# A change to a kernel

A Trainium2 kernel in raw Bass. Each change is traced through the code before it is run; then its result is given, and at the end why.

## The inputs

From the reference program:

~~~python
kernel_name = 'mk_decoder_postln_d4_seqx_r8_480f0d'
~~~

The reference program's inputs, by name, type and shape:

~~~text
x: float32 [8, 256, 256]
ctx_2048: float32 [8, 64, 256]
mask_BxS2_bk0: bool [8, 64]
L0_attn_W_qkv: float32 [768, 256]
L0_attn_b_qkv: float32 [768]
L0_attn_W_out: float32 [256, 256]
L0_attn_b_out: float32 [256]
L0_xattn_Wq: float32 [256, 256]
L0_xattn_bq: float32 [256]
L0_xattn_Wkv: float32 [256, 512]
L0_xattn_bkv: float32 [512]
L0_xattn_Wp: float32 [256, 256]
L0_xattn_bp: float32 [256]
L0_ffn_w1: float32 [704, 256]
L0_ffn_w2: float32 [704, 256]
L0_ffn_w3: float32 [256, 704]
L1_attn_w_qkv: float32 [5120, 256]
L1_attn_w_o: float32 [256, 2048]
L1_attn_q_norm_w: float32 [128]
L1_attn_q_norm_b: float32 [128]
L1_attn_k_norm_w: float32 [128]
L1_attn_k_norm_b: float32 [128]
L1_xattn_wq: float32 [256, 256]
L1_xattn_bq: float32 [256]
L1_xattn_wkv: float32 [512, 256]
L1_xattn_bkv: float32 [512]
L1_xattn_wp: float32 [256, 256]
L1_xattn_bp: float32 [256]
L1_ffn_w1: float32 [1024, 256]
L1_ffn_g1: float32 [256]
L1_ffn_w2: float32 [1024, 256]
L1_ffn_g2: float32 [256]
L1_ffn_w3: float32 [256, 1024]
L1_ffn_g3: float32 [1024]
L2_attn_Wq: float32 [256, 256]
L2_attn_Wk: float32 [256, 256]
L2_attn_Wv: float32 [256, 256]
L2_attn_Wo: float32 [256, 256]
L2_attn_rms_w: float32 [256]
L2_xattn_Wq: float32 [256, 256]
L2_xattn_Wg: float32 [256, 256]
L2_xattn_bg: float32 [256]
L2_xattn_Wkv: float32 [512, 256]
L2_xattn_Wo: float32 [256, 256]
L2_ffn_gate_w: float32 [1024, 256]
L2_ffn_gate_b: float32 [1024]
L2_ffn_val_w: float32 [1024, 256]
L2_ffn_val_b: float32 [1024]
L2_ffn_out_w: float32 [256, 1024]
L2_ffn_out_b: float32 [256]
L3_attn_Wq: float32 [256, 4096]
L3_attn_Wk: float32 [256, 512]
L3_attn_Wv: float32 [256, 512]
L3_attn_Wo: float32 [4096, 256]
L3_attn_q_norm_w: float32 [128]
L3_attn_k_norm_w: float32 [128]
L3_ffn_w_gate: float32 [1024, 256]
L3_ffn_w_up: float32 [1024, 256]
L3_ffn_w_down: float32 [256, 1024]
~~~

## The kernel

This version passes the check below. Parts that the changes do not touch are left out, as marked.

~~~python
from contextlib import ExitStack
import numpy as np
import concourse.bass as bass
from concourse import mybir
P = 128
SEQS = 8
TOK = 256
TT = TOK // P
DM = 256
KC = DM // P
CTX = 64
HEADS = 16
DH = DM // HEADS
PAD = 32
PCH = HEADS * PAD // P
# ... lines 16 to 28 left out
AX = mybir.AxisListType
BLOBS = [
# ... lines 31 to 54 left out
class Views(dict):
    def __init__(self, tile, entries):
        at = 0
# ... lines 58 to 66 left out
class Counted:
    def __init__(self, eng, own):
        self.eng, self.own, self.count = eng, own, {}
    def __call__(self, ins, sem=None, free=False):
        sem = self.own if sem is None else sem
        ins.then_inc(sem, 1)
        self.count[id(sem)] = self.count.get(id(sem), 0) + 1
        if not free:
            self.eng.wait_ge(sem, self.count[id(sem)])
class Core:
    def __init__(self, nc, ctx):
# ... lines 78 to 81 left out
        self.X = self.sb("X", [P, (SEQS + 2) * TT, DM])
        self.const = self.sb("const", [P, width(CONSTS)])
        self.k = Views(self.const, CONSTS)
        self.idb = self.sb("idb", [P, P], BF16)
# ... lines 86 to 96 left out
        self.oT = self.sb("oT", [P, KC, TOK])
# ... lines 98 to 101 left out
        self.ps = ctx.enter_context(nc.psum_tensor("ps", [P, 8, 512], F32))
        self.loaded = [ctx.enter_context(nc.semaphore(f"loaded_{name}")) for name, _ in BLOBS]
    def sb(self, name, shape, dt=F32):
        return self.ctx.enter_context(self.nc.sbuf_tensor("s_" + name, shape, dt))
    def bank(self, n, dt=F32):
        b = self.ps[:, n, :]
        return b if dt is F32 else b.bitcast(dt)
class Sublayer:
    def __init__(self, core, n):
        self.core, self.nc = core, core.nc
# ... lines 112 to 116 left out
        (self.x_copied, self.xT_made, self.xT_ready, self.y_made, self.var_ready, self.rstd_ready,
         self.vec_step, self.on_ready, self.oT_made, self.oT_ready, self.y_read) = self.sem(
# ... lines 119 to 124 left out
    def sb(self, name, shape, dt=F32):
        return self.ctx.enter_context(self.nc.sbuf_tensor(f"{self.tag}_{name}", shape, dt))
    def sem(self, *names):
        new = [self.ctx.enter_context(self.nc.semaphore(f"{self.tag}_{name}")) for name in names]
        self.sems += new
        return new
# ... lines 131 to 139 left out
    def pe_turn_x(self, pe, bank=0, t=0):
# ... lines 141 to 147 left out
    def act_xT(self, a, bank=0, t=0):
        c = self.core
        a.wait_ge(self.xT_made, t + 1)
        a.copy(c.XT[:], c.bank(bank).rearrange("p (k t) -> p k t", k=KC)).then_inc(self.xT_ready, 1)
# ... lines 152 to 162 left out
    def pe_project_on(self, pe, w, bank=1, t=0, tiles=range(TT)):
# ... lines 164 to 170 left out
    def act_oT(self, a, turn_bank=2, t=0):
        c = self.core
        a.wait_ge(self.oT_made, t + 1)
        a.copy(c.oT[:], c.bank(turn_bank).rearrange("p (k t) -> p k t", k=KC)).then_inc(self.oT_ready, 1)
    def vec_norm(self, v, i, bank, bias=None, apart=False):
# ... lines 176 to 198 left out
    def vec_norm_scale(self, v, at, t=0):
# ... lines 200 to 205 left out
    def vec_add_y(self, v, at, bank, bias, t=0):
# ... lines 207 to 248 left out
        last = pe.matmul(out, lhs(k), rhs(k), start=(k == 0), stop=(k == n - 1))
    return last
def causal_scores(pe, c, bank, q, k, K=slice(0, P)):
# ... lines 252 to 255 left out
        last = pe.matmul(out[:, j * P:(j + 1) * P], c.idb[:], c.causal[:], start=False, stop=True)
# ... lines 257 to 261 left out
def sublayer_l0_attn(core, n, prefetch):
    nc, c = core.nc, core
    PAIRS = HEADS // 2
    U = SEQS * PAIRS
# ... lines 266 to 281 left out
    with Sublayer(core, n) as S:
        w = S.w
        qT = S.sb("qT", [P, 2, 2, KC, TOK])
        kT = S.sb("kT", [P, 2, KC, TOK])
# ... lines 286 to 289 left out
        nmx = S.sb("negmax", [P, 4, TT, 2])
        ri = S.sb("rsums", [P, TT, HEADS])
        Xb = c.Xc
        (xb_ready, side_made, side_act, side_vec, scores_made, max_ready, exp_ready, turned, first_ready, second_ready,
         o_made, o_ready) = S.sem("xb_ready", "side_made", "side_act", "side_vec", "scores_made", "max_ready", "exp_ready",
# ... lines 295 to 300 left out
        def pe_side(pe, x):
            what, i = x
            m = number[x]
            if m:
                pe.wait_ge(side_act, act_through(steps[m - 1]))
                pe.wait_ge(side_vec, vec_through(steps[m - 1]))
# ... lines 307 to 310 left out
            elif what in ("Q", "K"):
                at = 0 if what == "Q" else KC
# ... lines 313 to 332 left out
            last.then_inc(side_made, 1)
        def act_side(a, x):
# ... lines 335 to 337 left out
            a.wait_ge(side_made, number[x] + 1)
# ... lines 339 to 345 left out
            last.then_inc(side_act, 1)
        def vec_side(v, x):
# ... lines 348 to 351 left out
            e.wait_ge(side_made, number[x] + 1)
# ... lines 353 to 370 left out
        with nc.Block() as block:
# ... lines 372 to 375 left out
            def _(pe):
                def scores(p):
                    i, m, ch, e = quad(p)
                    if p % PAIRS == 0:
                        pe.wait_ge(side_act, act_through(("K", i)))
                        pe.wait_ge(side_vec, vec_through(("Q", i)))
                    if p >= 2:
                        pe.wait_ge(exp_ready, p - 1)
# ... lines 384 to 392 left out
                    last.then_inc(scores_made, 1)
                def turn(p):
                    pe.wait_ge(exp_ready, p + 1)
                    if p:
                        pe.wait_ge(first_ready, p)
                        pe.wait_ge(second_ready, p)
                    for x in range(2):
                        last = turn_probs(pe, c.bank(4 + x), pr[:, p % 4, x, :], c.k["ident"])
                    last.then_inc(turned, 1)
                def values(q):
# ... lines 403 to 405 left out
                    if m == 0:
                        pe.wait_ge(side_vec, vec_through(("V", i)))
# ... lines 408 to 414 left out
                    last.then_inc(o_made, 1)
# ... lines 416 to 428 left out
            def _(a):
                def exps(p):
                    a.wait_ge(max_ready, p + 1)
                    if p >= 4:
                        a.wait_ge(turned, p - 3)
# ... lines 434 to 438 left out
                    last.then_inc(exp_ready, 1)
                def take_first(p):
                    a.wait_ge(turned, p + 1)
                    if p >= 4:
                        a.wait_ge(o_made, p // 2 - 1)
                    a.copy(prT[:, p // 2 % 2, 2 * (p % 2), :], c.bank(4)[:, 0:3 * P]).then_inc(first_ready, 1)
                def take_out(q):
                    a.wait_ge(o_made, q + 1)
                    a.copy(OT[:, q // 4 % 2, q % 4, :], c.bank(6)[:, 0:TOK]).then_inc(o_ready, 1)
# ... lines 448 to 460 left out
            def _(eng):
                v = Counted(eng, S.vec_step)
                def maxima(p):
                    eng.wait_ge(scores_made, p + 1)
                    s = c.ps[:, 2 * (p % 2):2 * (p % 2) + 2, :]
                    v(eng.tensor_reduce(nmx[:, p % 4, 0, :], s[:, :, 0:P], AX.X, ALU.max, negate=True), free=True)
                    v(eng.tensor_reduce(nmx[:, p % 4, 1, :], s[:, :, P:3 * P], AX.X, ALU.max, negate=True), max_ready, free=True)
                def take_second(p):
                    eng.wait_ge(turned, p + 1)
                    if p >= 4:
                        eng.wait_ge(o_made, p // 2 - 1)
# ... lines 472 to 474 left out
                for b in range(2):
                    for j in range(TT):
                        v(eng.memset(heads_of(V[:, b, j, :])[:, :, DH:DH + 1], 1.0), free=True)
                for x in steps[:4]:
                    vec_side(v, x)
                for s in SLOTS:
# ... lines 481 to 486 left out
                    i = s // PAIRS - 1
                    if s % PAIRS == 7 and i >= 0:
                        S.vec_norm_scale(v, i + 1, i)
            @block.gpsimd
            def _(g):
                g.wait_ge(S.loaded, 16)
                for i in range(SEQS):
                    if i:
                        g.wait_ge(side_vec, vec_through(("Y", i - 1)))
# ... lines 496 to 501 left out
def quantize_heads(v, x, am, sc, inv, tmp):
    e = v.eng
    v(e.tensor_reduce(am, heads_of(x), AX.X, ALU.max, apply_absolute_value=True))
    v(e.tensor_scalar(sc, am, 1.0 / 127.0, 1e-8, ALU.mult, ALU.max))
    v(e.reciprocal(inv, sc))
    v(e.tensor_tensor(heads_of(tmp), heads_of(x), spread(inv, DH), ALU.mult))
    v(e.tensor_scalar(tmp, tmp, MAGIC, MAGIC, ALU.add, ALU.subtract))
def sublayer_l0_cross(core, n, prefetch):
    nc, c = core.nc, core
    KEYS = SEQS * CTX
    KT = KEYS // P
    ROWS = 4 * DH
    QCH = HEADS * ROWS // P
    PAIRS = TT * HEADS // 2
# ... lines 516 to 522 stand in the diff
    for s in SLOTS:
        if s % PAIRS in STEP_AT:
            what, ahead = STEP_AT[s % PAIRS]
            i = s // PAIRS + ahead
            if 0 <= i < SEQS:
                step_at[s] = (what, i)
                steps.append((what, i))
    number = {x: m for m, x in enumerate(steps)}
    BY_ACT, BY_VEC = ("X", "T0", "T1", "oT"), ("Q", "Y")
    def act_through(x):
# ... lines 533 to 548 stand in the diff
        ks = S.sb("kscale", [P, 2, HEADS])
        rq = S.sb("rq", [P, TT, HEADS * ROWS], BF16)
        kT = S.sb("kT", [P, QCH, KEYS], BF16)
        qT = S.sb("qT", [P, 2, QCH, TOK], BF16)
        vT = S.sb("vT", [P, KC, KEYS])
        V = S.sb("V", [P, KT, DM], BF16)
# ... lines 555 to 571 stand in the diff
        K_TURN_BANK = (6, 0, 6, 1)
        def parts(j):
            return rq[:, j, :].rearrange("p (h r d) -> p r h d", h=HEADS, r=4)
        def turn_rows(pe, bank, j):
            for ch in range(QCH):
                last = pe.transpose(c.bank(bank, BF16)[:, ch * P:(ch + 1) * P], rq[:, j, ch * P:(ch + 1) * P], c.idb[:])
            return last
        def rows_of(bank):
            return c.bank(bank, BF16).rearrange("p (c t) -> p c t", c=QCH)
        def place(p):
            b, r = p // PAIRS, p % PAIRS
            return b, r // (PAIRS // TT), r % (PAIRS // TT)
        def pe_side(pe, x):
            what, i = x
            m = number[x]
            if m:
                pe.wait_ge(side_act, act_through(steps[m - 1]))
                pe.wait_ge(side_vec, vec_through(steps[m - 1]))
# ... lines 590 to 596 left out
            elif what in ("T0", "T1"):
                j = int(what[1])
                pe.wait_ge(q_parts, TT * i + j + 1)
                last = turn_rows(pe, 7, j)
            elif what == "oT":
# ... lines 602 to 605 left out
            else:
                for j in range(TT):
                    last = project(pe, halves[:, j, :], lambda k: c.oT[:, k, j * P:(j + 1) * P], lambda k: w["wp"][:, k, :])
            last.then_inc(side_made, 1)
        def act_side(a, x):
# ... lines 611 to 613 left out
            a.wait_ge(side_made, number[x] + 1)
            if what == "X":
                last = a.copy(c.XT[:], halves)
            elif what == "oT":
                last = a.copy(c.oT[:], halves)
            else:
                j = int(what[1])
                last = a.copy(qT[:, i % 2, :, j * P:(j + 1) * P], rows_of(7))
            last.then_inc(side_act, 1)
        def vec_side(v, x):
# ... lines 624 to 627 left out
            e.wait_ge(side_made, number[x] + 1)
            if what == "Q":
                if i:
                    e.wait_ge(q_parts, TT * i)
                v(e.tensor_tensor(row[:], halves, over(w["bq"], TT), ALU.add), side_vec)
                v(e.tensor_reduce(am[:], heads_of(flat(row[:]), 2 * HEADS), AX.X, ALU.max, apply_absolute_value=True))
                v(e.tensor_scalar(qs[:, i % 2, :], am[:], DH ** -0.5 / 127.0, 1e-8, ALU.mult, ALU.max))
                v(e.reciprocal(inv[:], qs[:, i % 2, :]))
                v(e.tensor_scalar(inv[:], inv[:], DH ** -0.5, None, ALU.mult), q_scaled)
            else:
                e.wait_ge(xb_ready, i + 1)
                v(e.tensor_tensor(c.R[:], Xb[:], halves, ALU.add), side_vec)
                S.vec_norm_stats(v)
        def pool_q(p, i):
            g = p.eng
            g.wait_ge(q_scaled, i + 1)
            if i:
                g.wait_ge(side_made, number["T1", i - 1] + 1)
            else:
                g.wait_ge(k_turned, KT)
            p(g.tensor_tensor(heads_of(flat(tmp[:]), 2 * HEADS), heads_of(flat(row[:]), 2 * HEADS), spread(inv[:], DH), ALU.mult))
            p(g.tensor_scalar(tmp[:], tmp[:], MAGIC, MAGIC, ALU.add, ALU.subtract))
            for j in range(TT):
                for part in range(3):
                    p(g.tensor_copy(parts(j)[:, part], heads_of(tmp[:, j, :])), q_parts if part == 2 else None, free=True)
        with nc.Block() as block:
# ... lines 654 to 659 stand in the diff
                    b, j, m = place(p)
                    if p == 0:
                        pe.wait_ge(kT_ready, KT)
# ... lines 663 to 698 stand in the diff
                for t in range(KT):
                    project(pe, c.bank(t)[:, 0:DM], lambda k: ctxT[:, k, t * P:(t + 1) * P],
                            lambda k: w["wk"][:, k, :]).then_inc(k_made, 1)
                for f in range(KC):
                    project(pe, c.bank(4 + f), lambda k: w["wv"][:, k, f * P:(f + 1) * P],
                            lambda k: ctxT[:, k, :]).then_inc(v_made, 1)
                for x in steps[:2]:
                    pe_side(pe, x)
                for t in range(KT):
# ... lines 708 to 712 left out
                pe.wait_ge(k_rows, KT)
                for t in range(KT):
                    for f in range(KC):
                        last = pe.transpose(c.bank(2 + t // 2)[:, (t % 2) * DM + f * P:(t % 2) * DM + (f + 1) * P],
                                            vT[:, f, t * P:(t + 1) * P], c.k["ident"])
                    if t % 2:
                        last.then_inc(v_turned, 1)
                for x in steps[2:4]:
                    pe_side(pe, x)
# ... lines 722 to 729 stand in the diff
                        values(s - VALUE_LAG)
            @block.scalar
            def _(a):
                def exps(p):
                    b, j, m = place(p)
                    a.wait_ge(max_ready, p + 1)
                    if p >= 3:
# ... lines 737 to 750 stand in the diff
                    a.activation(vT[:, f, :], c.bank(4 + f), ACT.Identity, bias=w["bv"][:, f:f + 1]).then_inc(vT_ready, 1)
                act_side(a, steps[0])
                for f in range(KC):
                    a.wait_ge(v_scaled, f + 1)
                    a.activation(vT[:, f, :], vT[:, f, :], ACT.Identity, bias=c.magic[:, 0:1], scale=vsc[:, f, 2:3]).then_inc(v_round, 1)
                for t in range(KT):
                    a.wait_ge(k_turned, t + 1)
                    a.copy(kT[:, :, t * P:(t + 1) * P], rows_of(K_TURN_BANK[t])).then_inc(kT_ready, 1)
                for x in steps[1:4]:
                    act_side(a, x)
# ... lines 761 to 768 stand in the diff
            def _(eng):
                v = Counted(eng, S.vec_step)
# ... lines 771 to 786 stand in the diff
                    if b:
                        eng.wait_ge(side_act, act_through(("oT", b - 1)))
                    v(eng.tensor_tensor(heads_of(flat(c.On[:]), 2 * HEADS), heads_of(c.bank(6), 2 * HEADS), spread(ri[:], DH), ALU.mult), o_read)
                    eng.sem_inc(S.on_ready, 1)
                eng.wait_ge(S.loaded, 16)
                for t in range(KT):
                    x = kx[:, t % 2, :]
                    eng.wait_ge(k_made, t + 1)
                    if t >= 2:
# ... lines 796 to 798 left out
                    v(eng.tensor_tensor(heads_of(x), heads_of(tmp[:, 0, :]), spread(ks[:, 0, :], DH), ALU.mult), k_rows)
                for f in range(KC):
                    eng.wait_ge(vT_ready, f + 1)
                    a_, s_, i_ = (vsc[:, f, x:x + 1] for x in range(3))
                    v(eng.tensor_reduce(a_, vT[:, f, :], AX.X, ALU.max, apply_absolute_value=True))
                    v(eng.tensor_scalar(s_, a_, 1.0 / 127.0, 1e-8, ALU.mult, ALU.max))
                    v(eng.reciprocal(i_, s_), v_scaled)
                vec_side(v, steps[1])
                for f in range(KC):
                    v(eng.tensor_scalar(w["wp"][:, f, :], w["wp"][:, f, :], vsc[:, f, 1:2], None, ALU.mult))
                for t in range(0, KT, 2):
                    eng.wait_ge(v_turned, t // 2 + 1)
                    v(eng.tensor_scalar(flat(V[:, t:t + 2, :]), c.bank(2 + t // 2), MAGIC, None, ALU.subtract), v_ready)
                    eng.sem_inc(v_ready, 1)
# ... lines 813 to 820 stand in the diff
                    if i >= 0 and s % PAIRS == VALUE_LAG - 1:
                        outputs(i)
                    if i >= 0 and s % PAIRS == 13:
                        S.vec_norm_scale(v, i + 1, i)
            @block.gpsimd
            def _(g):
                p = Counted(g, pool_step)
# ... lines 828 to 834 stand in the diff
                    x = kx[:, t % 2, :]
                    g.wait_ge(k_rows, t + 1)
                    if t >= 2:
                        g.wait_ge(k_turned, t - 1)
                    for part in range(3):
                        o = parts(t % 2)[:, part]
                        p(g.tensor_copy(o, heads_of(x)))
# ... lines 842 to 845 left out
                for s in SLOTS:
                    if 0 <= s - 1 < U:
                        steps_of(s - 1)
                    i = s // PAIRS
                    if s % PAIRS == 2 and i + 1 < SEQS:
                        pool_q(p, i + 1)
                    if i and s % PAIRS == 8:
                        if i > 1:
                            g.wait_ge(side_vec, vec_through(("Y", i - 2)))
                        g.tensor_tensor(Xb[:], c.X[:, i * TT:(i + 1) * TT, :], over(w["bp"], TT), ALU.add).then_inc(xb_ready, 1)
                    if i and s % PAIRS == 11:
                        S.pool_rstd(g, i - 1)
        S.clear()
def mean_abs(S, parts, count, tot, mean, junk):
    nc, c = S.nc, S.core
    M = len(parts)
    sums_ready, last_sum_ready, sums_made = S.sem("sums_ready", "last_sum_ready", "sums_made")
# ... lines 863 to 869 left out
    def vector(v):
        e = v.eng
        e.wait_ge(S.loaded, 16)
        for m, part in enumerate(parts[:-1]):
            v(e.tensor_reduce(tot[:, m:m + 1], part, AX.X, ALU.add, apply_absolute_value=True), sums_ready)
# ... lines 875 to 877 left out
def ternary_weights(S, parts, outs, scale, inv):
    c = S.core
    inv_ready, part_rounded = S.sem("inv_ready", "part_rounded")
    def scalar(a):
        a.wait_ge(inv_ready, 1)
        for m, part in enumerate(parts):
            if m:
                a.activation(part, part, ACT.Identity, bias=c.magic[:, 0:1], scale=inv[:, m:m + 1]).then_inc(part_rounded, 1)
    def vector(v):
        e = v.eng
        v(e.reciprocal(inv[:, 0:len(parts)], scale[:, 0:len(parts)]), inv_ready)
# ... lines 889 to 896 left out
def flat(ap):
    return ap.rearrange("p a b -> p (a b)")
def sublayer_l0_ffn(core, n, prefetch):
# ... lines 900 to 903 left out
    with Sublayer(core, n) as S:
# ... lines 905 to 908 left out
        gates_made, sig_ready, h_ready = S.sem("gates_made", "sig_ready", "h_ready")
        parts = [flat(w["w1"]), flat(w["w2"]), flat(w["w3"])]
        mean_pe, mean_act, mean_vec = mean_abs(S, parts, F704 * DM, tot, mean, flat(hT[:, 0])[:, 0:parts[2].shape[1]])
# ... lines 912 to 1018 left out
def sublayer_ternary_ffn(core, n, prefetch, kind):
# ... lines 1020 to 1027 left out
    with Sublayer(core, n) as S:
# ... lines 1029 to 1050 left out
        (tanh_ready, ln_ready, xi_ready, xi_turned, xiT_ready, xsum_ready, xmean_ready, xrr_ready,
         gu_made, pre_ready, silu_ready, gu_used, hsum_ready, hmean_ready, hrr_ready, u_ready, u_turned, uT_ready, had_made,
         hscale_ready, hround_ready, hi_ready, hi_turned, hiT_ready, y_tile) = S.sem(
# ... lines 1054 to 1060 left out
        with nc.Block() as block:
# ... lines 1062 to 1068 left out
            def _(a):
# ... lines 1070 to 1072 left out
                if norms:
                    a.wait_ge(tanh_ready, 1)
                    for m, part in enumerate(parts):
                        a.activation(part, part, ACT.Tanh, scale=inv[:, m:m + 1]).then_inc(tanh_ready, 1)
                    a.activation(lnp[:, 0:3], mean[:, 0:3], ACT.Ln, bias=c.ones[:, 0:1]).then_inc(ln_ready, 1)
                    a.activation(lnm[:, 0:3], mean[:, 0:3], ACT.Ln, bias=c.ones[:, 0:1], scale=-1.0).then_inc(ln_ready, 1)
# ... lines 1079 to 1095 left out
        def whole(v, out, scratch, sem, free=False):
            v(v.eng.tensor_scalar(out, scratch, MAGIC, levels - 1.0 if hadamard else levels, ALU.subtract, ALU.min), sem, free)
        def row(t):
            return c.X[:, TT + t, :]
        with nc.Block() as block:
# ... lines 1101 to 1161 left out
            def _(a):
# ... lines 1163 to 1166 left out
                def silu(t, hf):
# ... lines 1168 to 1171 left out
                    else:
# ... lines 1173 to 1175 left out
                        a.activation(gt[:, g % 2, :], c.bank(1 + 2 * (g % 2)), ACT.Silu,
                                     scale=f[:, t, 0:1]).then_inc(silu_ready, 1)
                if norms:
                    square_input(0)
                for s in range(NT + 3):
# ... lines 1181 to 1185 left out
                    if hadamard and 2 <= s < NT + 2:
                        a.wait_ge(u_turned, s - 1)
                        a.copy(flat(uT[:]), c.ps[:, 5:7, :].rearrange("p a b -> p (a b)")).then_inc(uT_ready, 1)
                    if s >= 3:
                        a.wait_ge(hi_turned, s - 2)
                        a.copy(hiT[:, (s - 3) % 2, :], c.bank(7, BF16)).then_inc(hiT_ready, 1)
# ... lines 1192 to 1204 left out
                    if 2 <= s < NT + 2:
# ... lines 1206 to 1210 left out
                        a.activation(qh[:], x, ACT.Identity, bias=c.magic[:, 0:1],
                                     scale=rc[:, s - 2, 2:3]).then_inc(hround_ready, 1)
# ... lines 1213 to 1344 left out
def sublayer_l1_cross(core, n, prefetch):
    nc, c = core.nc, core
    HC = HEADS // KC
    PAIRS = HEADS // 2
    VW = 2 * DH + 2
    U = TT * KC
    NS = SEQS
    with Sublayer(core, n) as S:
# ... lines 1353 to 1357 left out
        kT = S.sb("kT", [P, KC, SEQS + 1, CTX])
# ... lines 1359 to 1361 left out
        qT = S.sb("qT", [P, 2, KC, TOK])
        pr = S.sb("pr", [P, 2, HC * CTX])
        pT = S.sb("pT", [P, 2, HC * CTX])
# ... lines 1365 to 1368 left out
        (w_ready, w_turned, w_taken, ctx_ready, kv_made, xq_ready, q_made, q_ready, kd_ready, vd_ready, scores_made, diff_ready,
         exp_ready, turned, turned_ready, o_made, o_read) = S.sem(
            "w_ready", "w_turned", "w_taken", "ctx_ready", "kv_made", "xq_ready", "q_made", "q_ready", "kd_ready", "vd_ready",
            "scores_made", "diff_ready", "exp_ready", "turned", "turned_ready", "o_made", "o_read")
        def quantize_rows(v, out, x, sem):
# ... lines 1374 to 1379 left out
            for k in range(TT):
                v(e.tensor_scalar(out[:, k, :], tmp[:, k, :], MAGIC, sc[:, k:k + 1], ALU.subtract, ALU.mult), sem, free=k == 0)
# ... lines 1382 to 1399 left out
        def pool_keys_values(g, b, at):
# ... lines 1401 to 1403 left out
            g.tensor_copy(Vd[:, b].rearrange("p g c -> p (g c)"), Vall[:, at].rearrange("p g c -> p (g c)")).then_inc(vd_ready, 1)
        rows = [w["wq"][:, t:t + 1, :] for t in range(KC)] + [w["wp"][:, t:t + 1, :] for t in range(KC)]
        with nc.Block() as block:
# ... lines 1407 to 1459 left out
            def _(a):
                for t in range(len(rows)):
                    a.wait_ge(w_turned, t + 1)
                    out = (wqT if t < KC else wpT)[:, :, (t % KC) * P:(t % KC + 1) * P]
                    a.copy(out, c.bank(6 + t % 2)[:, 0:KC * P].rearrange("p (k t) -> p k t", k=KC)).then_inc(w_taken, 1)
# ... lines 1465 to 1475 left out
        with nc.Block() as block:
            @block.tensor
            def _(pe):
                def scores(u):
# ... lines 1480 to 1485 left out
                    pe.matmul(c.bank(4 + u % 2), qT[:, b % 2, ch, j * P:(j + 1) * P], kd[:, b % 2, ch].rearrange("p h m -> p (h m)"),
                              start=True, stop=True).then_inc(scores_made, 1)
                def turn(u):
                    pe.wait_ge(exp_ready, u + 1)
                    if u:
                        pe.wait_ge(turned_ready, u)
                    for g in range(4):
                        last = pe.transpose(c.bank(3)[:, g * P:(g + 1) * P], pr[:, u % 2, g * P:(g + 1) * P], c.k["ident"])
                    last.then_inc(turned, 1)
                def values(u):
                    b, j, ch = u // U, u // KC % TT, u % KC
                    pe.wait_ge(turned_ready, u + 1)
                    if b and u % U == 0:
                        pe.wait_ge(vd_ready, b)
                        pe.wait_ge(o_read, b)
# ... lines 1501 to 1504 left out
                    last.then_inc(o_made, 1)
# ... lines 1506 to 1526 left out
            def _(a):
                def take(u):
                    a.wait_ge(turned, u + 1)
                    if u >= 2:
                        a.wait_ge(o_made, u - 1)
                    a.copy(pT[:, u % 2, :], c.bank(3)).then_inc(turned_ready, 1)
                for u in range(NS * U + 1):
                    b, r = u // U, u % U
                    if u < NS * U:
                        a.wait_ge(diff_ready, u + 1)
                        a.activation(pr[:, u % 2, :], pr[:, u % 2, :], ACT.Exp).then_inc(exp_ready, 1)
# ... lines 1538 to 1544 left out
            def _(eng):
                v = Counted(eng, S.vec_step)
                def differences(u):
                    eng.wait_ge(scores_made, u + 1)
                    s_ = c.bank(4 + u % 2).rearrange("p (h m) -> p h m", h=HC)
                    v(eng.tensor_reduce(mx[:, u % U, :], s_, AX.X, ALU.max))
                    if u >= 2:
                        eng.wait_ge(turned, u - 1)
                    v(eng.tensor_tensor(pr[:, u % 2, :].rearrange("p (h m) -> p h m", h=HC), s_, spread(mx[:, u % U, :], CTX),
                                        ALU.subtract), diff_ready, free=True)
                def outputs(b):
                    eng.wait_ge(o_made, U * (b + 1))
# ... lines 1557 to 1563 left out
                    eng.sem_inc(o_read, 1)
# ... lines 1565 to 1582 left out
            def _(g):
                for b in range(NS):
                    if b:
                        g.wait_ge(scores_made, U * b)
                        g.wait_ge(o_made, U * b)
# ... lines 1588 to 1591 left out
def sublayer_grouped_attn(core, n, prefetch, kind):
    nc, c = core.nc, core
    gated = kind == "L1A"
    H = 16 if gated else 32
    KV, REP = 4, H // 4
    NG = H // 4
    HALF = WIDE // 2
    U = SEQS * H
# ... lines 1600 to 1612 left out
    before = {(i, g): tasks[k - 1][1:] if k else None for k, (_, i, g) in enumerate(tasks)}
# ... lines 1614 to 1633 left out
    with Sublayer(core, n) as S:
# ... lines 1635 to 1652 left out
        qT = S.sb("qT", [P, 2, 4, TOK])
        kT = S.sb("kT", [P, 2, KV, TOK])
        V = S.sb("V", [P, 2, TT, KV * WIDE])
        if gated:
            at = width(BLOBS[n + 1][1])
# ... lines 1658 to 1661 left out
        nmx, sm, ri = (S.sb(x, [P, H, TT]) for x in ("negmax", "sums", "rsums"))
        (v_made, v_ready, rows_made, sq_ready, stat_ready, pow_ready, nmr_ready, normed,
         rot_ready, side_made, side_taken, scores_made, max_ready, exp_ready, probs_ready, probs_turned, probsT_ready,
         o_made, o_used, part_made, part_added) = S.sem(
# ... lines 1666 to 1687 left out
        def pe_side(pe, x):
# ... lines 1689 to 1708 left out
            last.then_inc(side_made, 1)
        def act_side(a, x):
            what, i, g, b = x
            a.wait_ge(side_made, side_order[x] + 1)
            if what == "X":
                a.copy(XT(i)[:].rearrange("p k t -> p (k t)"), c.bank(2)).then_inc(side_taken, 1)
            elif what == "half":
                dst = kT[:, i % 2] if g == "K" else qT[:, g % 2]
                a.copy(dst[:, 2 * b:2 * b + 2, :].rearrange("p h t -> p (h t)"), c.bank(2)).then_inc(side_taken, 1)
            else:
                if i:
                    a.wait_ge(o_used, (i - 1) * H + g + 2)
                a.activation(GT[:, g:g + 2, :].rearrange("p h t -> p (h t)"), c.bank(2), ACT.Tanh, scale=0.5).then_inc(side_taken, 1)
# ... lines 1722 to 1731 left out
        def act_norm(a, i, g, j):
# ... lines 1733 to 1736 left out
            for s in range(4):
                last = a.activation(qn[:, j, s * P:(s + 1) * P], c.bank(j)[:, s * P:(s + 1) * P], ACT.Identity,
                                    scale=rstd[:, j, 4 * slot(g) + s:4 * slot(g) + s + 1], bias=nmr[:, j, s:s + 1])
            last.then_inc(normed, 1)
        def act_take_values(a, i, j):
            a.wait_ge(v_made, TT * i + j + 1)
            a.copy(V[:, i % 2, j, :], c.bank(j)).then_inc(v_ready, 1)
# ... lines 1744 to 1766 left out
        def vec_rotate(v, i, g, j):
# ... lines 1768 to 1773 left out
            if r >= 2:
                pi, pg = turned_tasks[r - 2]
                e.wait_ge(side_made, side_order["half", pi, pg, 1] + 1)
# ... lines 1777 to 1795 left out
        with nc.Block() as block:
# ... lines 1797 to 1800 left out
            def _(pe):
                def scores(u):
# ... lines 1803 to 1806 left out
                    if u >= 2:
                        pe.wait_ge(max_ready, u - 1)
                    bank = c.bank(4 + u % 2)
                    pe.matmul(bank[:, 0:P], qT[:, g % 2, s, 0:P], kT[:, i % 2, h // REP, 0:P], start=True, stop=True)
                    pe.matmul(bank[:, P:3 * P], qT[:, g % 2, s, P:TOK], kT[:, i % 2, h // REP, :], start=True,
                              stop=True).then_inc(scores_made, 1)
                def turn(u):
                    pe.wait_ge(probs_ready, u + 1)
                    if u:
                        pe.wait_ge(probsT_ready, u)
                    turn_probs(pe, c.bank(6), pr[:, u % 4, :], c.k["ident"]).then_inc(probs_turned, 1)
                def values(u):
# ... lines 1819 to 1826 left out
                    pe.matmul(c.bank(7)[:, P:TOK], V[:, i % 2, 1, d], prT[:, u % 2, TOK:TOK + P], start=False,
                              stop=True).then_inc(o_made, 1)
# ... lines 1829 to 1854 left out
            def _(a):
                def exps(u):
                    a.wait_ge(max_ready, u + 1)
# ... lines 1858 to 1860 left out
                    for j in range(TT):
                        cols = slice(0, P) if j == 0 else slice(P, 3 * P)
                        last = a.activation(pr[:, u % 4, cols], ms[:, u % 2, cols], ACT.Exp, bias=nmx[:, h, j:j + 1],
                                            scale=-1.0, accum_out=sm[:, h, j:j + 1])
                    last.then_inc(exp_ready, 1)
                def take_probs(u):
                    a.wait_ge(probs_turned, u + 1)
                    if u >= 2:
                        a.wait_ge(o_made, u - 1)
                    a.copy(prT[:, u % 2, :], c.bank(6)[:, 0:3 * P]).then_inc(probsT_ready, 1)
                def take_out(u):
                    a.wait_ge(o_made, u + 1)
                    if u >= 4:
                        a.wait_ge(part_made, u - 3)
                    a.copy(OT[:, u % 4, :], c.bank(7)[:, 0:TOK]).then_inc(o_used, 1)
# ... lines 1876 to 1895 left out
            def _(eng):
                v = Counted(eng, S.vec_step)
                def maxima(u):
# ... lines 1899 to 1902 left out
                    eng.wait_ge(scores_made, u + 1)
                    if u >= 2:
                        eng.wait_ge(exp_ready, u - 1)
                    s = c.bank(4 + u % 2)
                    for j in range(TT):
                        cols = slice(0, P) if j == 0 else slice(P, 3 * P)
                        last = eng.tensor_tensor_reduce(
                            out=ms[:, u % 2, cols], in0=s[:, cols], in1=hidden[:, P - j * P:2 * P],
                            scale=-1.0 if gated else nrs[:, j, 4 + h:5 + h], scalar=3e38, op0=ALU.add, op1=ALU.min,
# ... lines 1912 to 1915 left out
                def normalize(u):
                    eng.wait_ge(exp_ready, u + 1)
# ... lines 1918 to 1923 left out
                def take_out(u):
                    i, h = u // H, u % H
                    eng.wait_ge(o_made, u + 1)
# ... lines 1927 to 1985 left out
def sublayer_l2_attn(core, n, prefetch):
    nc, c = core.nc, core
    HALF = DH // 2
    U = HEADS // 2
    NS = SEQS
    with Sublayer(core, n) as S:
# ... lines 1992 to 1996 left out
        qT = S.sb("qT", [P, 2, 2, PCH, TOK])
# ... lines 1998 to 2004 left out
        (qk_made, v_made, v_ready, rp_ready, decayed, turned, turned_ready, kv_made, kv_ready, scores_made, sd_ready, o_made,
         o_ready, var2_ready, rs_ready) = S.sem(
# ... lines 2007 to 2027 left out
        def act_v(a, b, t=0):
            a.wait_ge(v_made, t + 1)
            for j in range(TT):
                a.copy(heads_of(V[:, b, j, :])[:, :, 0:DH], heads_of(c.bank(1)[:, j * DM:(j + 1) * DM])).then_inc(v_ready, 1)
# ... lines 2032 to 2035 left out
        def pe_piece(pe, x, t=0):
# ... lines 2037 to 2043 left out
            for ch in range(2 if x < 4 else PCH):
                for j in range(TT if x < 4 else 1):
                    src = rp[:, x // 2, j, (x % 2 * 2 + ch) * P:(x % 2 * 2 + ch + 1) * P] if x < 4 else qr[:, ch * P:(ch + 1) * P]
                    at = ch * TOK + j * P if x < 4 else ch * P
                    last = pe.transpose(bank[:, at:at + P], src, c.k["ident"])
            last.then_inc(turned, 1)
        def act_piece(a, b, x, t=0):
            a.wait_ge(turned, 5 * t + x + 1)
            dst = qT[:, b, x // 2, x % 2 * 2:x % 2 * 2 + 2, :] if x < 4 else qd[:]
            a.copy(dst.rearrange("p c t -> p (c t)"), c.bank((6, 2)[x % 2])).then_inc(turned_ready, 1)
# ... lines 2054 to 2078 left out
        def vec_sum(v, at, t=0):
# ... lines 2080 to 2123 left out
        with nc.Block() as block:
            @block.tensor
            def _(pe):
# ... lines 2127 to 2129 left out
                def scores(u):
# ... lines 2131 to 2135 left out
                    at, chunks = heads(u)
# ... lines 2137 to 2141 left out
                    last.then_inc(scores_made, 1)
                def values(u):
                    b = u // U
                    at, chunks = heads(u)
# ... lines 2146 to 2159 left out
                    last.then_inc(o_made, 1)
# ... lines 2161 to 2188 left out
            def _(a):
                def take_outputs(m):
                    a.wait_ge(o_made, 4 * m + 4)
# ... lines 2192 to 2211 left out
            def _(eng):
                v = Counted(eng, S.vec_step)
                def decay(u):
                    eng.wait_ge(scores_made, u + 1)
                    if u >= 3:
                        eng.wait_ge(o_made, u - 2)
# ... lines 2218 to 2261 left out
def sublayer_l2_cross(core, n, prefetch):
    nc, c = core.nc, core
    HC = HEADS // KC
    CW = P + HC
    NS = SEQS
    with Sublayer(core, n) as S:
# ... lines 2268 to 2271 left out
        KV = S.sb("KV", [P, 2, KC, CW])
# ... lines 2273 to 2276 left out
        (kv_made, k_min, k_exp, k_ready, sum_made, sum_ready, kv_copied, q_made, q_min, q_exp, q_ready, g_made, g_sum, g_ready,
         o_made) = S.sem(
            "kv_made", "k_min", "k_exp", "k_ready", "sum_made", "sum_ready", "kv_copied", "q_made", "q_min", "q_exp", "q_ready", "g_made",
            "g_sum", "g_ready", "o_made")
        with nc.Block() as block:
# ... lines 2282 to 2285 left out
            def _(pe):
# ... lines 2287 to 2292 left out
                for s_ in range(SEQS):
                    at = slice(CTX * (s_ % 2), CTX * (s_ % 2) + CTX)
# ... lines 2295 to 2301 left out
            def _(a):
                for m in range(SEQS // 2):
                    a.wait_ge(k_min, m + 1)
                    a.activation(ke[:, m], km[:, m], ACT.Exp).then_inc(k_exp, 1)
# ... lines 2306 to 2433 left out
def sublayer_l3_cross(core, n, prefetch):
    nc, c = core.nc, core
    NS = SEQS
    with Sublayer(core, n) as S:
# ... lines 2438 to 2445 left out
        pT = S.sb("pT", [CTX, TT, P])
        nmx, sm, ri = (S.sb(x, [P, 2, TT]) for x in ("negmax", "sums", "rsums"))
        ci_ready, scores_made, max_ready, exp_ready, turned, turned_ready = S.sem(
# ... lines 2449 to 2563 left out
        core = Core(nc, ctx)
# ... lines 2565 to 2678 left out
def kernel(**inputs):
# ... lines 2680 to 2690 left out
    def blob(entries, part):
        flat = [np.asarray(part[name]).reshape(P, -1) if name in part else np.zeros((P, columns(shape)), np.float32)
# ... lines 2693 to 2705 left out
~~~

## The check

Each version is built for the chip and then run in the instruction-level simulator with its race detector on. The run must end, and the outputs must be finite and agree with the reference within bounds. A version can fail by a data race, a semaphore race, a deadlock, NaN or inf, wrong values, a read of memory that it has not written, or a refusal by the build. The simulator fills memory that was never written with NaN and refuses most reads of bytes that still belong to an earlier tile. The race detector takes semaphore waits and drains, with what follows from them, as order. Queue order serves between TensorE's matmuls and transposes, except in the row-tile case below; on another engine it does not order a compute instruction's write after an earlier compute instruction's read, whatever the distance. It also counts as data races, when nothing orders them, two engines on one PSUM bank and 32-partition quadrant, reads included; two matmuls from different row tiles of one tiling mode into one bank and quadrant; and two Pool instructions in which different Q7 cores both read or both write the same 16 partitions, the cores being counted from each operand's start partition. A wait on an engine's compute instruction covers its earlier compute instructions. Most reads of SBUF or PSUM bytes last written under another tensor's name are refused, padding included.

## Change 1, to the kernel above

~~~diff
--- before.py
+++ after.py
@@ -516,7 +516,7 @@
     U = SEQS * PAIRS
     SLOTS = range(U + PAIRS)
     LN255 = float(np.log(255.0))
-    TURN_LAG, VALUE_LAG = 3, 5
+    VALUE_LAG = 6
     STEP_AT = {0: ("X", 1), 1: ("Q", 1), 6: ("T0", 1), 7: ("T1", 1), 9: ("oT", -1), 10: ("Y", -1)}
     steps = [("X", 0), ("Q", 0), ("T0", 0), ("T1", 0)]
     step_at = {}
@@ -533,16 +533,10 @@
         return sum(y[0] in BY_ACT for y in steps[:number[x] + 1])
     def vec_through(x):
         return sum(y[0] in BY_VEC for y in steps[:number[x] + 1])
-    def by_vec(p):
-        return p % 2 == 1
-    def act_turns(p):
-        return (p + 1) - (p + 1) // 2
-    def vec_turns(p):
-        return (p + 1) // 2
     with Sublayer(core, n) as S:
         w = S.w
         row = S.sb("row", [P, TT, DM])
-        kx = S.sb("kx", [P, 2, DM])
+        kx = c.oT
         tmp = S.sb("tmp", [P, TT, DM])
         am, inv = (S.sb(x, [P, 2 * HEADS]) for x in ("am", "inv"))
         qs = S.sb("qscale", [P, 2, 2 * HEADS])
@@ -555,17 +549,18 @@
         vsc = S.sb("vsc", [P, KC, 4])
         pf = S.sb("pf", [P, 3, 2, KEYS])
         ph = S.sb("ph", [P, 4, 2, KEYS], BF16)
-        pT = S.sb("pT", [P, 3, 2, KEYS], BF16)
+        pT = S.sb("pT", [P, 4, 2, KEYS], BF16)
         nmx, nms = (S.sb(x, [P, 4, 2]) for x in ("negmax", "bias"))
         sm = S.sb("sums", [P, 2, 2 * HEADS])
         ri = S.sb("rsums", [P, 2 * HEADS])
         Xb = c.Xc
         (k_made, k_rows, k_parts, k_turned, kT_ready, v_made, vT_ready, v_scaled, v_round, v_turned, v_ready, zeroed, xb_ready,
-         q_scaled, q_parts, side_made, side_act, side_vec, scores_made, max_ready, exp_ready, steps_ready, turned,
-         act_turned, vec_turned, o_made, o_read, pool_step) = S.sem(
+         q_scaled, q_parts, side_made, side_act, side_vec, scores_made, max_ready, exp_ready, steps_ready,
+         o_made, o_read, pool_step) = S.sem(
             "k_made", "k_rows", "k_parts", "k_turned", "kT_ready", "v_made", "vT_ready", "v_scaled", "v_round", "v_turned",
             "v_ready", "zeroed", "xb_ready", "q_scaled", "q_parts", "side_made", "side_act", "side_vec", "scores_made",
-            "max_ready", "exp_ready", "steps_ready", "turned", "act_turned", "vec_turned", "o_made", "o_read", "pool_step")
+            "max_ready", "exp_ready", "steps_ready", "o_made", "o_read", "pool_step")
+        turned = S.sem("turned_0", "turned_1", "turned_2", "turned_3")
         ctxT = c.k["cT"].rearrange("p k b m -> p k (b m)")
         side = c.bank(7)
         halves = side.rearrange("p (j d) -> p j d", j=2)
@@ -654,6 +649,12 @@
             @block.sync
             def _(sp):
                 prefetch(sp)
+                for p in range(U):
+                    sp.wait_ge(steps_ready, p + 1)
+                    if p >= 4:
+                        sp.wait_ge(o_made, p - 3)
+                    sp.dma_start_transpose(out=pT[:, p % 4].rearrange("p x (t q) -> p (x t) q", q=P), in_=flat(ph[:, p % 4])).then_inc(
+                        turned[p % 4], 16)
             @block.tensor
             def _(pe):
                 def scores(p):
@@ -663,36 +664,21 @@
                         pe.wait_ge(v_ready, KT)
                     if p % PAIRS == 0:
                         pe.wait_ge(side_act, act_through(("T1", b)))
-                    if p >= 2:
-                        pe.wait_ge(exp_ready, p - 1)
+                    if p >= 3:
+                        pe.wait_ge(exp_ready, p - 2)
                     for x in range(2):
                         r = slice(ROWS * x, ROWS * x + ROWS)
-                        last = pe.matmul(c.bank(2 * (p % 2) + x), qT[r, b % 2, m, j * P:(j + 1) * P], kT[r, m, :], start=True, stop=True)
+                        last = pe.matmul(c.bank(2 * (p % 3) + x), qT[r, b % 2, m, j * P:(j + 1) * P], kT[r, m, :], start=True, stop=True)
                     last.then_inc(scores_made, 1)
-                def turn(p):
-                    pe.wait_ge(steps_ready, p + 1)
-                    if p >= 2:
-                        if by_vec(p - 2):
-                            pe.wait_ge(vec_turned, vec_turns(p - 2))
-                        else:
-                            pe.wait_ge(act_turned, act_turns(p - 2))
-                    o = c.bank(4 + p % 2, BF16)
-                    for x in range(2):
-                        for t in range(KT):
-                            last = pe.transpose(o[:, x * KEYS + t * P:x * KEYS + (t + 1) * P], ph[:, p % 4, x, t * P:(t + 1) * P], c.idb[:])
-                    last.then_inc(turned, 1)
                 def values(p):
                     b, j, m = place(p)
-                    if by_vec(p):
-                        pe.wait_ge(vec_turned, vec_turns(p))
-                    else:
-                        pe.wait_ge(act_turned, act_turns(p))
+                    pe.wait_ge(turned[p % 4], 16 * (p // 4 + 1))
                     if b and p % PAIRS == 0:
                         pe.wait_ge(o_read, b)
                     for x in range(2):
                         h = 2 * m + x
                         for t in range(KT):
-                            last = pe.matmul(c.bank(6)[:, j * DM + h * DH:j * DM + (h + 1) * DH], pT[:, p % 3, x, t * P:(t + 1) * P],
+                            last = pe.matmul(c.bank(6)[:, j * DM + h * DH:j * DM + (h + 1) * DH], pT[:, p % 4, x, t * P:(t + 1) * P],
                                              V[:, t, h * DH:(h + 1) * DH], start=(t == 0), stop=(t == KT - 1))
                     last.then_inc(o_made, 1)
                 pe.wait_ge(S.loaded, 16)
@@ -722,8 +708,6 @@
                 for s in SLOTS:
                     if s < U:
                         scores(s)
-                    if 0 <= s - TURN_LAG < U:
-                        turn(s - TURN_LAG)
                     if s in step_at:
                         pe_side(pe, step_at[s])
                     if 0 <= s - VALUE_LAG < U:
@@ -737,14 +721,9 @@
                         a.wait_ge(steps_ready, p - 2)
                     for x in range(2):
                         at = j * HEADS + 2 * m + x
-                        last = a.activation(pf[:, p % 3, x, :], c.bank(2 * (p % 2) + x), ACT.Exp, scale=qs[:, b % 2, at:at + 1],
+                        last = a.activation(pf[:, p % 3, x, :], c.bank(2 * (p % 3) + x), ACT.Exp, scale=qs[:, b % 2, at:at + 1],
                                             bias=nms[:, p % 4, x:x + 1], accum_out=sm[:, b % 2, at:at + 1])
                     last.then_inc(exp_ready, 1)
-                def take(p):
-                    a.wait_ge(turned, p + 1)
-                    if p >= 3:
-                        a.wait_ge(o_made, p - 2)
-                    a.copy(flat(pT[:, p % 3]), c.bank(4 + p % 2, BF16)).then_inc(act_turned, 1)
                 a.wait_ge(S.loaded, 16)
                 for f in range(KC):
                     a.wait_ge(v_made, f + 1)
@@ -761,8 +740,6 @@
                 for s in SLOTS:
                     if s < U:
                         exps(s)
-                    if 0 <= s - TURN_LAG < U and not by_vec(s - TURN_LAG):
-                        take(s - TURN_LAG)
                     if s in step_at:
                         act_side(a, step_at[s])
             @block.vector
@@ -771,16 +748,11 @@
                 def maxima(p):
                     b, j, m = place(p)
                     eng.wait_ge(scores_made, p + 1)
-                    v(eng.tensor_reduce(nmx[:, p % 4, :], c.ps[:, 2 * (p % 2):2 * (p % 2) + 2, :], AX.X, ALU.max, negate=True))
+                    v(eng.tensor_reduce(nmx[:, p % 4, :], c.ps[:, 2 * (p % 3):2 * (p % 3) + 2, :], AX.X, ALU.max, negate=True))
                     for x in range(2):
                         at = j * HEADS + 2 * m + x
                         v(eng.tensor_scalar(nms[:, p % 4, x:x + 1], nmx[:, p % 4, x:x + 1], qs[:, b % 2, at:at + 1], LN255,
                                             ALU.mult, ALU.add), max_ready if x else None, free=True)
-                def take(p):
-                    eng.wait_ge(turned, p + 1)
-                    if p >= 3:
-                        eng.wait_ge(o_made, p - 2)
-                    v(eng.tensor_copy(flat(pT[:, p % 3]), c.bank(4 + p % 2, BF16)), vec_turned, free=True)
                 def outputs(b):
                     v(eng.reciprocal(ri[:], sm[:, b % 2]))
                     eng.wait_ge(o_made, PAIRS * (b + 1))
@@ -813,8 +785,6 @@
                 for s in SLOTS:
                     if s < U:
                         maxima(s)
-                    if 0 <= s - TURN_LAG < U and by_vec(s - TURN_LAG):
-                        take(s - TURN_LAG)
                     if s in step_at:
                         vec_side(v, step_at[s])
                     i = s // PAIRS - 1
@@ -828,7 +798,7 @@
                 def steps_of(u):
                     g.wait_ge(exp_ready, u + 1)
                     if u >= 4:
-                        g.wait_ge(turned, u - 3)
+                        g.wait_ge(turned[u % 4], 16 * (u // 4))
                     p(g.tensor_scalar(ph[:, u % 4], pf[:, u % 3], MAGIC, MAGIC, ALU.add, ALU.subtract), steps_ready, free=True)
                 p(g.memset(rq[:], 0.0))
                 for t in range(KT):
~~~

### Trace

**1. Hunks in order.**
- Constants: `TURN_LAG` goes, `VALUE_LAG` becomes 6.
- `by_vec`, `act_turns`, `vec_turns` go. `kx` becomes `c.oT`.
- `pT` goes from 3 to 4 slots. Three semaphores go and a list `turned` of four arrives.
- Sync block: a loop of `U` = 128 transposing DMAs, `ph[:, p % 4]` to `pT[:, p % 4]`.
- PE: score banks `2 * (p % 3) + x`, wait `exp_ready, p - 2`, `turn` removed, `values` waits `turned[p % 4]`.
- ACT and Vector: `take` removed, bank index modulo 3.
- Pool: `steps_of` waits `turned[u % 4]`.

**2. Names and space.** No printed line still uses `by_vec`, `act_turned`, `vec_turned` or `TURN_LAG`. `S.sem` returns the list `new`, so `turned[k]` indexes it and `self.sems += new` registers it for clearing. The old `kx` freed 2·256·4 = 2048 bytes per partition. The fourth `pT` slot adds 2·512·2 = 2048 bytes, so the net is zero. Semaphores grow by one; the kernel's total cannot be formed from the printed lines.

**3. `kx = c.oT`.** The shape is `[P, KC, TOK]` = [128, 2, 256] F32, equal to the old [128, 2, 256]. Vector writes row set `t % 2` before `k_rows`; Pool reads it after `k_rows`. Could ACT overwrite it early? The first `a.copy(c.oT[:], halves)` is step ("oT", 0), at slot 25. It needs `side_made` from a PE that has passed `pe.wait_ge(k_rows, KT)` and the K turns. ACT itself passed `a.wait_ge(k_turned, t + 1)` for t = 3. The PE wait on `k_parts` is in left-out lines. A second chain exists: `pool_q(1)` follows all the K copies on Pool, and each copy is waited on by `Counted`. Its `q_parts` increments feed T0 of sequence 1 at slot 6, and PE reaches oT 0 later. No stale name arises: the bytes are rewritten under the same tensor before use.

**4. Score banks.** Pairs 0, 1, 2, 3 take banks 0-1, 2-3, 4-5, 0-1. `scores(3)` waits `exp_ready` ≥ 1, so exps(0) is complete, and exps(0) followed `max_ready` of maxima(0). `scores(64)` waits 62, so exps(61) has finished; 61 % 3 = 64 % 3 = 1. `scores(127)` waits 125, covering exps(124). Both readers of a bank are done before it is rewritten.
Banks 4 and 5 formerly held turned probabilities and earlier the V projection. ACT read the latter before `vT_ready`. Vector waits for that before its later `v_ready` increments, and `scores(0)` has `pe.wait_ge(v_ready, KT)`. Banks 2 and 3, read by Vector for V, close the same way. Banks 0, 1 and 6 from `K_TURN_BANK` close with `kT_ready, KT`. Nothing else in the slot loop touches 4 or 5.

**5. Looser lookahead and four-slot statistics.** Does maxima(p) overwrite `nms[:, p % 4]` while exps(p - 4) reads it? It needs `scores_made` p + 1, hence exps(p - 3) done, which covers p - 4. The reads of `nmx` by `tensor_scalar` at p - 4 are covered by `max_ready`, which those exps waited for.
`qs[:, i % 2]` is closer. For i = 2, Vector writes at slot 17, while exps(15) reads `qs[:, 0]`. `scores(17)` now waits only for `exp_ready` 15, that is exps(14). Is exps(15) still pending? The Q step of Vector waits `side_made`; `pe_side` for Q waits `side_act` through ("X", 2). ACT issues that copy at slot 16, after exps(16), and a wait on it covers the earlier ones. The one-pair gap is therefore bridged by `pe.wait_ge(side_act, act_through(steps[m - 1]))`.

**6. `ph`, `pf`, `sm`.** exps(p) waits `steps_ready` p - 2, so steps(p - 3) has read `pf[:, p % 3]`. steps_of(4) waits `turned[0]` ≥ 16: DMA 0 has landed and so has read `ph[:, 0]`. steps_of(70) waits `turned[2]` ≥ 16·17 = 272; DMAs 2, 6, …, 66 number 17. steps_of(127) waits `turned[3]` ≥ 496, 31 DMAs, the last being 123. Sums of b + 2 are written only after Vector's later `max_ready`, past `outputs(b)`.

**7. `pT`.** DMA 4 waits `o_made` ≥ 1, so values(0) has read slot 0. DMA 127 waits 124, values(123). values(0) waits 16, values(70) waits `turned[2]` ≥ 288, values(127) waits `turned[3]` ≥ 512. The DMA page of the Trainium skill says that only the full sixteen means all data landed, and warns about two flights on one semaphore. Can DMAs p and p + 4 overlap? DMA p + 4 needs `steps_ready` p + 5, and steps_of(p + 4) waited for DMA p's full count. So each semaphore has one DMA in flight, and no other increment can meet a pending wait: DMA p + 4 also waits for values(p).

**8. The transposing DMA.** The DMA page of the Trainium skill asks for the SP or ACT queue, a 2-byte dtype, an SBUF destination, partitions in multiples of 16 and 32-byte alignment. Issue is from `sp`, both tensors are BF16, partitions are 128, and slot offsets are multiples of 2048 bytes. The input is [128, 1024]. The output view has (x t) = 8 blocks of stride 128, merging 512 and 128 legally, so it is [128, 8, 128]. The needed result is out[k, 4x + t, q] = in[q, 512x + 128t + k], the natural blocked transpose and the layout `values` reads as `pT[:, p % 4, x, t * P:(t + 1) * P]`. The Trainium skill does not say how the builder lays out a three-dimensional output, so a residual risk stays here. Other transposing streams: the printed lines show none, the whole loop sits on one queue; `prefetch`'s body is left out.

**9. Progress.** Could the rings lock? PE at slot s needs exps(s - 3), that needs steps(s - 6), that needs DMA s - 10, that needs values(s - 14). PE has issued values up to s - 7 by then. values(p) at slot p + 6 needs DMA p, which needs steps(p) (Pool slot p + 1, after exps(p)) and values(p - 4), issued at slot p + 2. Pool's `pool_q` at slot 2 waits for the Q scaling of slot 1, behind scores already allowed.
The `prefetch` on SP comes first, and its body is left out.

**10. Output timing.** `outputs(i)` runs at `s % PAIRS == 5`. For i = 0 that is slot 21, where PE issues values(15), and `o_made` 16 is met. values(16) at slot 22 waits `o_read` 1, set at Vector's slot 21. PE's oT step is at slot 25 and follows. The last, i = 7, falls at slot 133, with values(127) issued there; SLOTS ends at 143. `outputs(b)` guards `c.On` by `side_act` of oT b - 1. The removed `take` waits guarded only `pT` and banks 4 and 5.

**11. End.** Every DMA is awaited by a `values` before the block ends, so the clear meets no late increment.

**12. Weighing.** No ordering gap is left standing in the printed lines. The riskiest new access is the DMA write of `pT[:, p % 4]`, closed by `sp.wait_ge(o_made, p - 3)` before it and `pe.wait_ge(turned[p % 4], 16 * (p // 4 + 1))` after it. What remains is the operand form of the blocked transpose: a refusal or wrong layout is the chief way this forecast could miss. The version is expected to pass.

Verdict before the run: it passes the check (chance of passing: 80 in 100).

### Result

The version failed with a data race.

~~~text
RaceCondition: Single-core race (core 0)
READ(L0X_sums) without proper synchronization with prior op WRITE(L0X_sums) which is Activation instruction #674, but this READ is only synchronized with Activation instructions through #673.
Prior Instruction I-6402 : ACT Activation wait:S[L0X_steps_ready]>=123 out=[dt.float32@L0X_pf_set+2048:[[3072, 128], [1, 512]], dt.float32@L0X_sums_set+58:[[64, 128], [1, 1]]] in=[dt.float32@ps_set+2048:[[4096, 128], [1, 512]], dt.float32@L0X_bias_set+2:[[8, 128], [1, 1]], dt.float32@L0X_qscale_set+58:[[64, 128], [1, 1]], 0] func=ActivationFunctionType.Exp 
Current Instruction I-7421 : DVE Reciprocal out=[dt.float32@L0X_rsums_set:[[32, 128], [1, 32]]] in=[dt.float32@L0X_sums_set+32:[[64, 128], [1, 32]]]  update:S[L0X_vec_step]++1
~~~

## Trying a fix

`outputs(7)` takes `v(eng.reciprocal(ri[:], sm[:, b % 2]))` before its `o_made` wait. The writer waits `steps_ready` for 123, which is p - 2, so it is the first activation of exps(125): j = 1, m = 5, `at` = 26, and half 1 of `sm` starts at 32, giving offset 58. For earlier b, slot 16(b + 1) + 5 has passed later maxima, whose scores waited for the exps. For b = 7 the last maxima is 127; `scores(127)` waits `exp_ready` 125, so only exps(124) is covered. The removed Vector `take(127)` waited `turned` 128, behind all the exps. The repair must order every exps of b before the reciprocal. Moving the `o_made` wait up would also do, through Pool and the DMA; a wait on `exp_ready` names the writer directly.

~~~diff
--- before.py
+++ after.py
@@ -755,4 +755,5 @@
                                             ALU.mult, ALU.add), max_ready if x else None, free=True)
                 def outputs(b):
+                    eng.wait_ge(exp_ready, PAIRS * (b + 1))
                     v(eng.reciprocal(ri[:], sm[:, b % 2]))
                     eng.wait_ge(o_made, PAIRS * (b + 1))
~~~

For b = 7 the wait asks for 128, the count after exps(127), so every sum that the reciprocal reads is written. Vector has by then issued maxima(127), and exps need only that and Pool's steps, so no cycle arises. Later increments come from ACT in order and cannot disturb the count. No space or semaphore is added. The block layout of the transposing DMA may still give wrong values that the race hid; that is the main risk left. Chance of passing: 84 in 100.

The patched version passed the check.

The run confirms the wait on `exp_ready` and also bears out the transposed layout that the forecast doubted; the patched version was not run on a chip. The patch cures the fault and keeps the whole change. For b below 7 it adds no order that is not already there. At b = 7 it gives up only an early reciprocal. Moving the `o_made` wait up, the other place, was not run.

## Why change 1 failed

The check as stated decides: Vector may read `sm` only after a wait covering the ACT write. Before the change, Vector's `take(127)` at slot 130 supplied that order before `outputs(7)`.

A chip is exposed too: engines order themselves only through semaphores (the Trainium skill's architecture page). Nothing holds the reciprocal back, so old sums are likely inverted. Not run on a chip.

The trace in hindsight. Step 10 went wrong. It says "The removed `take` waits guarded only `pT` and banks 4 and 5", which looks at the buffers the block touched and not at the order its `turned` wait carried to later Vector reads. It placed `outputs(7)` at slot 133 but asked only about `o_made`, which is waited on after the reciprocal. Step 6 tested the reuse of `sm` by b + 2 (write after read) and never the read after write.

The printed code showed it: `if s < U:` ends the maxima at 127, and `STEP_AT` gives Vector nothing from slot 128 until Y at 138. Step 12's "No ordering gap is left standing" fell with this. The counts 272 and 496 for `turned` in step 6 and the `qs` chain in step 5 hold. The blocked transpose doubted in step 8 passed in the patched version's simulator run.

To carry over. When a change removes a wait or lengthens a lookahead, list every later read or write, on that engine and on the engines that wait for it, that relied on the order it carried. Recount the slots after the last pair has been issued as well, where no newer wait makes up for the lost one.
